# A change to a kernel

A Trainium2 kernel in Tile. Each change is traced through the code before it is run; then its result is given, and at the end why.

## The inputs

From the reference program:

~~~python
kernel_name = 'mk_sandwich_d1_jaxref_r4_7a4c79'
_drawn_inputs = setup_inputs
def setup_inputs(seed: int=0):
    np.random.seed(seed)
    _w = jnp.asarray
    def _L0_attn_setup():
        import jax, jax.numpy as jnp
        import numpy as np
        B, N, D = (8, 256, 256)
        H = 16
        HD = D // H
        key = jax.random.key(seed)
        ks = jax.random.split(key, 5)
        s = 0.02
        return {'x': jax.random.normal(ks[0], (B, N, D), dtype=jnp.float32), 'w_attn': jax.random.normal(ks[1], (D, 3 * D), dtype=jnp.float32) * s, 'b_attn': jnp.zeros((3 * D,), dtype=jnp.float32), 'w_proj': jax.random.normal(ks[2], (D, D), dtype=jnp.float32) * s, 'b_proj': jnp.zeros((D,), dtype=jnp.float32)}
    _L0_attn_in = _L0_attn_setup()
    def _L0_ffn_setup():
        import jax, jax.numpy as jnp
        import numpy as np
        D_IN, D_HID = (256, 1024)
        def _ternary(key, shape):
            return jax.random.randint(key, shape, -1, 2).astype(jnp.float32)
        def _tlin(x, w, s):
            return jnp.einsum('bsi,oi->bso', x, w) * s
        key = jax.random.key(seed)
        ks = jax.random.split(key, 12)
        inv = lambda fan: 1.0 / np.sqrt(fan).astype(np.float32)
        return {'x': jax.random.normal(ks[0], (4, 512, D_IN), dtype=jnp.float32), 'w1_w': _ternary(ks[1], (D_HID, D_IN)), 'w1_s': jax.random.uniform(ks[2], (D_HID,), dtype=jnp.float32) * inv(D_IN), 'w2_w': _ternary(ks[3], (D_HID, D_IN)), 'w2_s': jax.random.uniform(ks[4], (D_HID,), dtype=jnp.float32) * inv(D_IN), 'h1_w': _ternary(ks[5], (D_HID, D_HID)), 'h1_s': jax.random.uniform(ks[6], (D_HID,), dtype=jnp.float32) * inv(D_HID), 'h2_w': _ternary(ks[7], (D_HID, D_HID)), 'h2_s': jax.random.uniform(ks[8], (D_HID,), dtype=jnp.float32) * inv(D_HID), 'w3_w': _ternary(ks[9], (D_IN, D_HID)), 'w3_s': jax.random.uniform(ks[10], (D_IN,), dtype=jnp.float32) * inv(D_HID)}
    _L0_ffn_in = _L0_ffn_setup()
    _d = {'L0_attn_x': _L0_attn_in['x'], 'L0_attn_w_attn': _L0_attn_in['w_attn'], 'L0_attn_b_attn': _L0_attn_in['b_attn'], 'L0_attn_w_proj': _L0_attn_in['w_proj'], 'L0_attn_b_proj': _L0_attn_in['b_proj'], 'L0_ffn_w1_w': _L0_ffn_in['w1_w'], 'L0_ffn_w1_s': _L0_ffn_in['w1_s'], 'L0_ffn_w2_w': _L0_ffn_in['w2_w'], 'L0_ffn_w2_s': _L0_ffn_in['w2_s'], 'L0_ffn_h1_w': _L0_ffn_in['h1_w'], 'L0_ffn_h1_s': _L0_ffn_in['h1_s'], 'L0_ffn_h2_w': _L0_ffn_in['h2_w'], 'L0_ffn_h2_s': _L0_ffn_in['h2_s'], 'L0_ffn_w3_w': _L0_ffn_in['w3_w'], 'L0_ffn_w3_s': _L0_ffn_in['w3_s']}
    _x0 = _d['L0_attn_x']
    _d['L0_attn_x'] = jax.random.normal(jax.random.fold_in(jax.random.key(seed), 1), (1, 4096, 256), dtype=_x0.dtype)
    del _x0
    return _d
def setup_inputs(seed=0):
    import zlib
    import numpy as np
    out = dict(_drawn_inputs(seed))
    spreads = {'L0_attn_b_attn': (0.0, 0.1), 'L0_attn_b_proj': (0.0, 0.1)}
    factors = {}
    for name, (base, spread) in spreads.items():
        noise = np.random.default_rng([zlib.crc32(name.encode()), seed]).standard_normal(out[name].shape)
        drawn = base * np.exp(spread * noise) if base else spread * noise
        out[name] = jnp.asarray(drawn.astype(out[name].dtype))
    for name, factor in factors.items():
        out[name] = (out[name] * factor).astype(out[name].dtype)
    return out
~~~

## The kernel

This version passes the check below.

~~~python
from collections import deque
from contextlib import ExitStack
from itertools import chain, cycle
import concourse.bass as bass
import concourse.tile as tile
from concourse import mybir
from concourse._compat import with_exitstack
from concourse.masks import make_identity
F32 = mybir.dt.float32
F32R = mybir.dt.float32r
AF = mybir.ActivationFunctionType
ALU = mybir.AluOpType
AX = mybir.AxisListType
PSUM = bass.MemoryType.PSUM
P = 128
QB = 512
NT = QB // P
NEG = -1.0e30
EPS = 1e-5
LAG = 2
LEAD = 3
class Background:
    BESIDE = "beside"
    def __init__(self, beside=lambda: None):
        self.work = deque()
        self.beside = beside
    def piece(self, gen):
        done = next(gen, False)
        while done == self.BESIDE:
            self.beside()
            done = next(gen, False)
        return done
    def add(self, name, gen, size, first=False):
        self.work.insert(0 if first else len(self.work), [name, gen, size])
    def step(self):
        while self.work:
            head = self.work[0]
            head[2] = max(head[2] - 1, 0)
            if self.piece(head[1]) is not False:
                return
            self.work.popleft()
    def pace(self, left):
        for _ in range(-(-sum(size for *_, size in self.work) // left)):
            self.step()
    def finish(self, name=None):
        while self.work and (name is None or any(w[0] == name for w in self.work)):
            self.step()
@with_exitstack
def sandwich_kernel(
    ctx: ExitStack,
    tc: tile.TileContext,
    x: bass.AP,
    w_attn: bass.AP,
    b_attn: bass.AP,
    w_proj: bass.AP,
    b_proj: bass.AP,
    w1: bass.AP,
    w1_s: bass.AP,
    w2: bass.AP,
    w2_s: bass.AP,
    h1: bass.AP,
    h1_s: bass.AP,
    h2: bass.AP,
    h2_s: bass.AP,
    w3: bass.AP,
    w3_s: bass.AP,
    out: bass.AP,
):
    nc = tc.nc
    S, D = x.shape
    F = w1.shape[1]
    H = 16
    HD = D // H
    HW = 32
    VW = HD + 1
    G = H // 4
    NB = S // QB
    DC = D // P
    FC = F // P
    SCALE = HD ** -0.5
    const = ctx.enter_context(tc.tile_pool(name="const", bufs=1))
    xpool = ctx.enter_context(tc.tile_pool(name="xpool", bufs=3))
    scratch = ctx.enter_context(
        tc.tile_pool(name="scratch", bufs=1, space=bass.MemoryType.DRAM)
    )
    stat = ctx.enter_context(tc.tile_pool(name="stat", bufs=3))
    def rows(src, j):
        return src[j * QB : (j + 1) * QB, :].rearrange("(t p) d -> p t d", p=P)
    def load_block(j, src=x):
        t = xpool.tile([P, NT, D], F32, tag="x", name=f"x{j}")
        nc.sync.dma_start(out=t, in_=rows(src, j))
        return t
    x1 = [
        scratch.tile([QB, D], F32, tag=f"x1_{j}", name=f"x1_{j}") for j in range(NB)
    ]
    xb = {j: load_block(j) for j in range(2)}
    flag = ctx.enter_context(tc.tile_pool(name="flag", bufs=1)).tile(
        [1, 1], mybir.dt.int32, tag="flag", name="flag"
    )
    sources = {"w1": w1, "w2": w2, "h1": h1, "h2": h2, "w3": w3}
    rounded = {
        key: scratch.tile(list(src.shape), F32, tag=f"r_{key}", name=f"r_{key}")
        for key, src in sources.items()
    }
    ident = const.tile([P, P], F32, tag="ident", name="ident")
    make_identity(nc, ident)
    neghalf = const.tile([P, NT], F32, tag="neghalf", name="neghalf")
    nc.gpsimd.memset(neghalf, -0.5)
    def layernorm_stats(src, mv, t):
        st = stat.tile([P, nc.vector.BN_STATS_DIM], F32, tag="bn", name="bn")
        nc.vector.bn_stats(st, src)
        nc.vector.bn_aggr(mv[:, t, :], st)
    def mean_of(src, mv, t):
        junk = const.tile([P, D], F32, tag="junk", name="junk")
        nc.scalar.activation(
            junk, src, AF.Identity, scale=-1.0 / D, accum_out=mv[:, t, 0:1]
        )
    def spread_of(src, mv, t):
        junk = const.tile([P, D], F32, tag="junk", name="junk")
        nc.scalar.activation(
            junk, src, AF.Square, bias=mv[:, t, 0:1], accum_out=mv[:, t, 1:2]
        )
    def rstd_of(mv):
        ve = stat.tile([P, NT], F32, tag="ve", name="ve")
        nc.gpsimd.tensor_scalar(ve, mv[:, :, 1], 1.0 / D, EPS, ALU.mult, ALU.add)
        rstd = stat.tile([P, NT], F32, tag="rstd", name="rstd")
        nc.gpsimd.tensor_tensor(rstd, ve, neghalf, ALU.pow)
        return rstd
    def shift_and_scale(dst, src, mv, rstd, t, engine):
        engine.tensor_scalar(
            dst, src, mv[:, t, 0:1], rstd[:, t : t + 1], ALU.add, ALU.mult
        )
    def layernorm_rstd(mv):
        n = mv.shape[1]
        ve = stat.tile([P, n], F32, tag=f"ve{n}", name="ve")
        nc.vector.tensor_scalar_add(ve, mv[:, :, 1], EPS)
        rstd = stat.tile([P, n], F32, tag=f"rstd{n}", name="rstd")
        nc.gpsimd.tensor_tensor(rstd, ve, neghalf[:, 0:n], ALU.pow)
        return rstd
    def normalize(dst, src, mv, rstd, t, engine=nc.vector):
        engine.tensor_scalar(
            dst, src, mv[:, t, 0:1], rstd[:, t : t + 1], ALU.subtract, ALU.mult
        )
    pieces = ctx.enter_context(tc.tile_pool(name="pieces", bufs=1))
    def piece(tag, name, dtype=F32):
        return pieces.tile([P, QB], dtype, tag=tag, name=name)
    def weight_pieces(key, tags):
        return {
            (c, o): piece(tag, f"{key}_{c}_{o}", F32R) for (c, o), tag in tags.items()
        }
    spare = [f"{t}{i}" for t in ("wqk", "full", "hi", "lo") for i in range(2)]
    TAGS = {key: {(c, o): spare.pop(0) for c in range(DC) for o in range(2)} for key in ("w1", "w2")}
    for key, at in (("h1", 0), ("h2", FC)):
        TAGS[key] = {(c, o): f"k{at + c}_{o}" for o in range(2) for c in range(FC)}
    def load_pieces(src, tiles):
        for (c, o), t in tiles.items():
            nc.sync.dma_start(
                out=t.bitcast(F32), in_=src[c * P : (c + 1) * P, o * QB : (o + 1) * QB]
            )
    wp = const.tile([P, DC, D], F32, tag="wp", name="wp")
    bp = const.tile([P, D], F32, tag="bp", name="bp")
    weighed = [scratch.tile([G, P, QB], F32, tag=f"av_{j}", name=f"avd_{j}") for j in range(NB)]
    inverse = [scratch.tile([H, QB], F32, tag=f"inv_{j}", name=f"invd_{j}") for j in range(NB)]
    PREP, PROJECT, NORM = 26, 28, 12
    def project(j, room):
        last = j == NB - 1
        xj = load_block(j)
        sums = stat.tile([P, H * QB // P], F32, tag="sums", name=f"sums_{j}")
        heads = weighed[j].rearrange("g (h e) n -> (g h) e n", e=HW)
        nc.sync.dma_start(out=sums, in_=heads[:, HD, :].rearrange("h (a n) -> h a n", a=8))
        for _ in range(5 if 1 < j < NB - 1 else 3):
            yield True
        nc.vector.reciprocal(sums, sums)
        yield True
        nc.sync.dma_start(out=inverse[j].rearrange("h (a n) -> (h a) n", a=8), in_=sums)
        oT, inv = room.features(j)
        for c in range(DC):
            mine = slice(8 * c, 8 * (c + 1))
            nc.sync.dma_start(out=oT[:, c, :], in_=heads[mine, 0:HD, :])
            nc.sync.dma_start(
                out=inv[:, c, :],
                in_=inverse[j][mine, None, :].to_broadcast([8, HD, QB]),
            )
        for _ in range(4):
            yield True
        for c in range(DC):
            nc.gpsimd.tensor_tensor(oT[:, c, :], oT[:, c, :], inv[:, c, :], ALU.mult)
            yield True
        for _ in range(2):
            yield True
        y = room.tokens(j)
        mv = stat.tile([P, NT, 2], F32, tag="mv", name=f"mvy_{j}")
        for half in range(0, NT, 2):
            ps = room.bank(f"py_{j}_{half}").rearrange("p (t f) -> p t f", t=2)
            for t in range(2):
                for c in range(DC):
                    nc.tensor.matmul(
                        ps[:, t, :],
                        lhsT=oT[:, c, (half + t) * P : (half + t + 1) * P],
                        rhs=wp[:, c, :],
                        start=(c == 0),
                        stop=(c == DC - 1),
                    )
                yield Background.BESIDE
            if last:
                nc.vector.tensor_tensor(
                    y[:, half : half + 2, :],
                    ps,
                    bp[:, None, :].to_broadcast([P, 2, D]),
                    ALU.add,
                )
                for t in range(half, half + 2):
                    layernorm_stats(y[:, t, :], mv, t)
            else:
                nc.scalar.copy(y[:, half : half + 2, :], ps)
                nc.gpsimd.tensor_tensor(
                    y[:, half : half + 2, :],
                    y[:, half : half + 2, :],
                    bp[:, None, :].to_broadcast([P, 2, D]),
                    ALU.add,
                )
            yield True
        if not last:
            for t in range(NT):
                mean_of(y[:, t, :], mv, t)
                yield True
                spread_of(y[:, t, :], mv, t)
                yield True
        rstd = (layernorm_rstd if last else rstd_of)(mv)
        for t in range(NT):
            (normalize if last else shift_and_scale)(
                y[:, t, :], y[:, t, :], mv, rstd, t, nc.gpsimd
            )
            nc.gpsimd.tensor_tensor(y[:, t, :], y[:, t, :], xj[:, t, :], ALU.add)
            yield True
        nc.sync.dma_start(out=rows(x1[j], 0), in_=y)
        yield True
    def norm_block(j, room, done):
        xj = xb[j] = load_block(0, x1[j])
        for _ in range(3):
            yield True
        mv = stat.tile([P, NT, 2], F32, tag="mv", name=f"mvf_{j}")
        for t in range(NT):
            layernorm_stats(xj[:, t, :], mv, t)
            yield True
        rstd = layernorm_rstd(mv)
        xh = room.tokens(j)
        for t in range(NT):
            normalize(xh[:, t, :], xj[:, t, :], mv, rstd, t)
        yield True
        pts = [room.bank(f"ptf_{j}_{c}") for c in range(DC)]
        for c in range(DC):
            for t in range(NT):
                nc.tensor.transpose(
                    pts[c][:, t * P : (t + 1) * P], xh[:, t, c * P : (c + 1) * P], ident
                )
        done(pts)
        yield True
    ALL_ENGINES = {
        mybir.EngineType.PE,
        mybir.EngineType.Pool,
        mybir.EngineType.DVE,
        mybir.EngineType.Activation,
        mybir.EngineType.SP,
    }
    def load_scale(pool, src, tag):
        s = pool.tile([P, FC], F32, tag=tag, name=tag)
        nc.gpsimd.dma_start(out=s, in_=src.rearrange("(c p) -> p c", p=P))
        return s
    s1 = load_scale(const, w1_s, "s1")
    s2 = load_scale(const, w2_s, "s2")
    sh1 = load_scale(const, h1_s, "sh1")
    sh2 = load_scale(const, h2_s, "sh2")
    xT0 = [
        const.tile([P, DC, QB], F32R, tag=f"xT0{p}", name=f"xT0{p}") for p in "hl"
    ]
    with ExitStack() as actx:
        aw = actx.enter_context(tc.tile_pool(name="aw", bufs=1))
        kv = actx.enter_context(tc.tile_pool(name="kv", bufs=1))
        wk2 = actx.enter_context(tc.tile_pool(name="wk2", bufs=2))
        wk1 = actx.enter_context(tc.tile_pool(name="wk1", bufs=1))
        qp = actx.enter_context(tc.tile_pool(name="qp", bufs=3))
        ep = actx.enter_context(tc.tile_pool(name="ep", bufs=5))
        ps_s = actx.enter_context(tc.tile_pool(name="ps_s", bufs=2, space=PSUM))
        ps_av = actx.enter_context(tc.tile_pool(name="ps_av", bufs=1, space=PSUM))
        ps_m = actx.enter_context(tc.tile_pool(name="ps_m", bufs=3, space=PSUM))
        def bank(name):
            return ps_m.tile([P, 512], F32, tag="m", name=name)
        def two_banks(name):
            return ps_s.tile([P, 2, QB], F32, tag="s", name=name)
        class Room:
            def bank(self, name):
                return two_banks(name)[:, 0, :]
            def features(self, j):
                return [wk1.tile([P, DC, QB], F32, tag=t, name=f"{t}o_{j}") for t in ("o", "T")]
            def tokens(self, j):
                return wk1.tile([P, NT, D], F32, tag="y", name=f"y_{j}")
        wqk = [piece(f"wqk{d}", f"wqk{d}") for d in range(DC)]
        for d in range(DC):
            nc.scalar.dma_start(out=wqk[d], in_=w_attn[d * P : (d + 1) * P, 0 : 2 * D])
        wv = aw.tile([P, DC, D], F32, tag="wv", name="wv")
        nc.scalar.dma_start(
            out=wv, in_=w_attn[:, 2 * D : 3 * D].rearrange("(c p) f -> p c f", p=P)
        )
        bv = aw.tile([P, DC], F32, tag="bv", name="bv")
        nc.scalar.dma_start(out=bv, in_=b_attn[2 * D : 3 * D].rearrange("(c p) -> p c", p=P))
        bqk = aw.tile([P, 2 * DC], F32, tag="bqk", name="bqk")
        nc.scalar.dma_start(out=bqk, in_=b_attn[0 : 2 * D].rearrange("(s p) -> p s", p=P))
        nc.vector.tensor_scalar(bqk[:, 0:DC], bqk[:, 0:DC], SCALE, None, ALU.mult)
        two = aw.tile([P, 2], F32, tag="two", name="two")
        nc.vector.tensor_reduce(
            two,
            ident.rearrange("p (i pr e) -> p pr i e", i=2, pr=2)[:, :, :, 0:2],
            AX.XY,
            ALU.add,
        )
        identr = aw.tile([P, P], F32R, tag="identr", name="identr")
        nc.vector.tensor_copy(identr, ident)
        ones = [aw.tile([P, P], F32R, tag=f"ones{pr}", name=f"ones{pr}") for pr in range(2)]
        for pr in range(2):
            nc.vector.tensor_copy(ones[pr], two[:, pr : pr + 1].to_broadcast([P, P]))
        nc.scalar.dma_start(out=wp, in_=w_proj.rearrange("(c p) f -> p c f", p=P))
        nc.scalar.dma_start(out=bp, in_=b_proj.partition_broadcast(P))
        mask = aw.tile([P, QB], F32, tag="mask", name="mask")
        nc.gpsimd.memset(mask, 0.0)
        nc.gpsimd.affine_select(
            out=mask[:, QB - P : QB],
            in_=mask[:, QB - P : QB],
            compare_op=ALU.is_ge,
            fill=NEG,
            base=0,
            pattern=[[-1, P]],
            channel_multiplier=1,
        )
        vb, qT, mT = [], {}, {}
        halves_of = {
            (s, j): scratch.tile([H, 2, 2, HD, QB], F32, tag=f"{s}_{j}", name=f"{s}_{j}")
            for s in "kq"
            for j in range(NB)
        }
        def features(j, s, c, engine):
            i = "qk".index(s)
            ps = two_banks(f"p{s}_{j}_{c}")[:, 0, :]
            for d in range(DC):
                nc.tensor.matmul(
                    ps,
                    lhsT=wqk[d][:, i * D + c * P : i * D + (c + 1) * P],
                    rhs=xTs[j][:, d, :],
                    start=(d == 0),
                    stop=(d == DC - 1),
                )
                yield Background.BESIDE
            full = piece(f"full{c % 2}", f"full{s}_{j}_{c}")
            nc.scalar.activation(
                full,
                ps,
                AF.Identity,
                bias=bqk[:, i * DC + c : i * DC + c + 1],
                scale=1.0 if i else SCALE,
            )
            hi = piece(f"hi{c % 2}", f"hi{s}_{j}_{c}")
            engine.tensor_copy(hi.bitcast(F32R), full)
            lo = piece(f"lo{c % 2}", f"lo{s}_{j}_{c}")
            engine.tensor_tensor(lo.bitcast(F32R), full, hi.bitcast(F32R), ALU.subtract)
            for half, part in enumerate((hi, lo)):
                for d in range(2):
                    at = (d, half) if i else (half, d)
                    nc.sync.dma_start(
                        out=halves_of[s, j][8 * c : 8 * (c + 1), at[0], at[1]], in_=part
                    )
        def load_rows(tag, name, key, j, h):
            t = (piece if key == "k" else query)(tag, name, F32R)
            nc.sync.dma_start(
                out=t.bitcast(F32),
                in_=halves_of[key, j][h : h + 2].rearrange("h a b d n -> (h a b d) n"),
            )
            return t
        def query(tag, name, dtype):
            return qp.tile([P, QB], dtype, tag=tag, name=name)
        def queries(j, g):
            qT[j, g] = [
                load_rows(f"q{pr}", f"q{pr}_{j}_{g}", "q", j, 4 * g + 2 * pr) for pr in range(2)
            ]
        chunks = [(n, c) for n in range(G * NB) for c in range(n // G + 1)]
        RING = 2 * NB
        kT, asked = {}, [0]
        def keys(n, c):
            for pr in range(2):
                kT[n, c, pr] = load_rows(
                    f"k{asked[0] % RING}_{pr}", f"k{n}_{c}_{pr}", "k", c, 4 * (n % G) + 2 * pr
                )
            asked[0] += 1
        def ask(n, kt):
            while asked[0] < len(chunks) and chunks[asked[0]][0] <= n + 2:
                if asked[0] >= RING and chunks[asked[0] - RING] >= (n, (kt - 1) // NT):
                    return
                if n >= 2 * G and kt % 2:
                    return
                keys(*chunks[asked[0]])
                if n >= 2 * G:
                    return
        xTs = {}
        def prep(j, engine=nc.gpsimd):
            xj = xb[j] if j in xb else load_block(j)
            for _ in range(3):
                yield True
            mv = stat.tile([P, NT, 2], F32, tag="mv", name=f"mv_{j}")
            ahead = j < 2
            for t in range(NT):
                if ahead:
                    layernorm_stats(xj[:, t, :], mv, t)
                else:
                    mean_of(xj[:, t, :], mv, t)
                    yield True
                    spread_of(xj[:, t, :], mv, t)
                yield True
            v_j = kv.tile([P, NT, H * VW + HD], F32, tag=f"v{j}", name=f"v{j}")
            vb.append(v_j)
            nc.gpsimd.memset(v_j[:, :, H * VW :], 0.0)
            v_heads = v_j[:, :, 0 : H * VW].rearrange("p t (h e) -> p t h e", e=VW)
            nc.gpsimd.memset(v_heads[:, :, :, HD:VW], 1.0)
            rstd = (layernorm_rstd if ahead else rstd_of)(mv)
            for t in range(NT):
                (normalize if ahead else shift_and_scale)(
                    xj[:, t, :], xj[:, t, :], mv, rstd, t, engine
                )
                yield True
            for _ in range(3):
                yield True
            xT = xTs[j] = wk1.tile([P, DC, QB], F32, tag="T", name=f"xT_{j}")
            ps = two_banks(f"pt_{j}")
            for c in range(DC):
                for t in range(NT):
                    nc.tensor.transpose(
                        ps[:, c, t * P : (t + 1) * P], xj[:, t, c * P : (c + 1) * P], ident
                    )
            nc.scalar.copy(xT, ps)
            yield True
            for s in "kq":
                for c in range(DC):
                    yield from features(j, s, c, engine)
                    yield True
            for half in range(0, NT, 2):
                ps = two_banks(f"pv_{j}_{half}")[:, 0, :].rearrange("p (t f) -> p t f", t=2)
                for t in range(2):
                    for c in range(DC):
                        nc.tensor.matmul(
                            ps[:, t, :],
                            lhsT=xT[:, c, (half + t) * P : (half + t + 1) * P],
                            rhs=wv[:, c, :],
                            start=(c == 0),
                            stop=(c == DC - 1),
                        )
                    yield Background.BESIDE
                nc.scalar.copy(
                    v_heads[:, half : half + 2, :, 0:HD],
                    ps.rearrange("p t (h d) -> p t h d", d=HD),
                )
                yield True
        def maxima(j, g):
            mcol = mcols[g % 2]
            neg = stat.tile([P, NT, 4], F32, tag="neg", name=f"neg_{j}_{g}")
            for t in range(NT):
                mx = stat.tile([P, 4, NB], F32, tag="mx", name=f"mx_{j}_{g}_{t}")
                for c in range(j + 1):
                    n = QB if c < j else (t + 1) * P
                    yield [(j, g, t, c, pr, n, mx, neg, mcol) for pr in (1, 0)]
        class MaxUnit:
            def __init__(self, j, g, t, c, pr, n, mx, neg, mcol):
                self.at = j, g, t, c, pr
                self.n, self.mx, self.neg, self.mcol = n, mx, neg, mcol
                self.ps = {h: bank(f"pm_{j}_{g}_{t}_{c}_{h}") for h in (2 * pr, 2 * pr + 1)}
                self.diagonal = c == j
            def products(self):
                j, g, t, c, pr = self.at
                n = self.n
                for i, ps in enumerate(self.ps.values()):
                    r = slice(i * P // 2, (i + 1) * P // 2)
                    nc.tensor.matmul(
                        ps[:, 0:n],
                        lhsT=qT[j, g][pr][r, t * P : (t + 1) * P],
                        rhs=kT[G * j + g, c, pr][r, 0:n],
                        start=True,
                        stop=True,
                    )
            def finish(self):
                j, g, t, c, pr = self.at
                n = self.n
                for h, ps in self.ps.items():
                    if not self.diagonal:
                        nc.vector.tensor_reduce(
                            self.mx[:, h, c : c + 1], ps[:, 0:n], AX.X, ALU.max
                        )
                        continue
                    nc.vector.tensor_tensor_reduce(
                        out=ps[:, 0:n],
                        in0=ps[:, 0:n],
                        in1=mask[:, QB - n : QB],
                        scale=1.0,
                        scalar=-3.0e38,
                        op0=ALU.add,
                        op1=ALU.max,
                        accum_out=self.mx[:, h, c : c + 1],
                    )
                if not (self.diagonal and pr == 0):
                    return False
                neg, mcol = self.neg, self.mcol
                nc.vector.tensor_reduce(
                    neg[:, t, :], self.mx[:, :, 0 : j + 1], AX.X, ALU.max, negate=True
                )
                if t < NT - 1:
                    return False
                high = stat.tile([P, NT, 4], F32R, tag="high", name=f"high_{j}_{g}")
                nc.vector.tensor_copy(high, neg)
                col = mcol.rearrange("p t (i pr e) -> p t pr i e", i=2, pr=2)
                by_pair = [a.rearrange("p t (pr i) -> p t pr i", pr=2) for a in (neg, high)]
                nc.vector.tensor_copy(col[:, :, :, :, 0], by_pair[1])
                nc.vector.tensor_tensor(col[:, :, :, :, 1], *by_pair, ALU.subtract)
                return True
            def to_rows(self):
                j, g = self.at[:2]
                ps = two_banks(f"pmt_{j}_{g}")[:, 0, :]
                for t in range(NT):
                    nc.tensor.matmul(
                        ps[:, t * P : (t + 1) * P],
                        lhsT=self.mcol[:, t, :],
                        rhs=identr,
                        start=True,
                        stop=True,
                    )
                mrow = wk2.tile([P, QB], F32R, tag="mrow", name=f"mrow_{j}_{g}")
                nc.vector.tensor_copy(mrow, ps)
                mT[j, g] = mrow
        class ScoreUnit:
            def __init__(self, j, g, kt, pr, alone=False):
                self.at = j, g, kt, pr
                c, tt = divmod(kt, NT)
                self.k = kT[G * j + g, c, pr][:, tt * P : (tt + 1) * P]
                self.diagonal = c == j
                self.q0 = tt * P if self.diagonal else 0
                name = f"s_{j}_{g}_{kt}_{pr}"
                if alone:
                    self.ps = [bank(f"{name}_{i}") for i in range(2)]
                else:
                    both = ps_s.tile([P, 2, QB], F32, tag="s", name=name)
                    self.ps = [both[:, i, :] for i in range(2)]
                self.sources = [p[:, None, :] for p in self.ps] if alone else [both]
            def products(self):
                j, g, kt, pr = self.at
                for m in range(2):
                    for i in range(2):
                        r = slice(i * P // 2, (i + 1) * P // 2)
                        nc.tensor.matmul(
                            self.ps[i][:, self.q0 :],
                            lhsT=(self.k, ones[pr])[m][r, :],
                            rhs=(qT[j, g][pr], mT[j, g])[m][r, self.q0 :],
                            start=(m == 0),
                            stop=(m == 1),
                        )
            def finish(self):
                j, g, kt, pr = self.at
                q0 = self.q0
                e = ep.tile([P, 2, QB], F32, tag="e", name=f"e_{j}_{g}_{kt}_{pr}")
                at = 0
                for ps in self.sources:
                    n = ps.shape[1]
                    nc.scalar.activation(e[:, at : at + n, q0:], ps[:, :, q0:], AF.Exp)
                    at += n
                if self.diagonal:
                    at = e[:, :, q0 : q0 + P]
                    nc.gpsimd.affine_select(
                        out=at,
                        in_=at,
                        compare_op=ALU.is_ge,
                        fill=0.0,
                        base=0,
                        pattern=[[0, 2], [1, P]],
                        channel_multiplier=-1,
                    )
                return e
        class Values:
            def __init__(self):
                self.queue = deque()
                self.av = None
            def add(self, j, g, kt, q0, es, now):
                self.queue.append((now + LAG, j, g, kt, q0, es))
            def step(self, now):
                if not self.queue or self.queue[0][0] > now:
                    return
                _, j, g, kt, q0, es = self.queue.popleft()
                last = NT * (j + 1) - 1
                if self.av is None:
                    self.av = ps_av.tile([P, QB], F32, tag="av", name=f"av_{j}_{g}")
                for h in range(4):
                    o = (4 * g + h) * VW
                    nc.tensor.matmul(
                        self.av[h * HW : (h + 1) * HW, q0:],
                        lhsT=vb[kt // NT][:, kt % NT, o : o + HW],
                        rhs=es[h // 2][:, h % 2, q0:],
                        start=(kt == 0),
                        stop=(kt == last),
                    )
                if kt == last:
                    av_sb = wk1.tile([P, QB], F32, tag="av_sb", name=f"av_sb_{j}_{g}")
                    nc.scalar.copy(av_sb, self.av)
                    self.av = None
                    nc.sync.dma_start(out=weighed[j][g], in_=av_sb)
                    if g == G - 1 and j < NB - 1:
                        bg.add(("project", j), project(j, room), PROJECT)
        mcols = [aw.tile([P, NT, P], F32R, tag=f"mcol{i}", name=f"mcol{i}") for i in range(2)]
        for mcol in mcols:
            nc.gpsimd.memset(mcol.bitcast(F32), 0.0)
        PW = 256
        fit = aw.tile([P, PW], F32, tag="fit", name="fit")
        nc.gpsimd.memset(fit, 1.0)
        def halve_weights():
            places = [
                (key, (slice(c * P, (c + 1) * P), slice(o, o + PW)))
                for key, src in sources.items()
                for c in range(src.shape[0] // P)
                for o in range(0, src.shape[1], PW)
            ]
            loaded, done = deque(), deque()
            def load(key, at):
                w = wk2.tile([P, PW], F32, tag="wc", name="wc")
                nc.sync.dma_start(out=w, in_=sources[key][at])
                loaded.append(w)
            def store():
                key, at, hi = done.popleft()
                nc.sync.dma_start(out=rounded[key][at], in_=hi.bitcast(F32))
            load(*places[0])
            yield True
            for n, (key, at) in enumerate(places):
                if done:
                    store()
                if n + 1 < len(places):
                    load(*places[n + 1])
                w = loaded.popleft()
                hi = wk2.tile([P, PW], F32R, tag="wh", name="wh")
                nc.gpsimd.tensor_copy(hi, w)
                nc.gpsimd.tensor_tensor(w, w, hi, ALU.subtract)
                nc.gpsimd.tensor_scalar(w, w, 0.0, None, ALU.is_equal)
                nc.gpsimd.tensor_tensor(fit, fit, w, ALU.mult)
                done.append((key, at, hi))
                yield True
            store()
        def count_low():
            col = stat.tile([P, 1], F32, tag="col", name="col")
            nc.vector.tensor_reduce(col, fit, AX.X, ALU.add)
            ps = two_banks("pcol")[:, 0, :]
            nc.tensor.transpose(ps[0:1, 0:P], col, ident)
            total = stat.tile([1, 1], F32, tag="total", name="total")
            nc.vector.tensor_reduce(total, ps[0:1, 0:P], AX.X, ALU.add)
            nc.vector.tensor_scalar(flag, total, float(P * PW), None, ALU.is_lt)
        bg = Background(lambda: unit_beside())
        halving = halve_weights()
        actx.enter_context(tc.manual_schedule(engines=ALL_ENGINES))
        room = Room()
        def first_features(pts):
            for c in range(DC):
                hi, lo = (t[:, c, :] for t in xT0)
                nc.scalar.copy(hi, pts[c])
                nc.vector.tensor_tensor(lo, pts[c], hi, ALU.subtract)
        items = [(j, g) for j in range(NB) for g in range(G)]
        count = [NT * (j + 1) for j, g in items]
        first = [sum(count[:n]) for n in range(len(items) + 1)]
        stream = (pair for item in items for pair in maxima(*item))
        rows_due = deque()
        def issue(unit):
            unit.products()
            done = unit.finish()
            if done is True:
                rows_due.append((now + 4, unit))
            return done
        def rows_of(limit):
            while rows_due and rows_due[0][0] <= limit:
                rows_due.popleft()[1].to_rows()
        ahead, begun_pair, item = [], [], (0, 0)
        def unit_beside():
            j, g = item
            if not begun_pair and 1 <= j < NB - 1 and g < G - 1 and len(ahead) < NT:
                begun_pair.extend(next(stream))
                ahead.append(1)
            if begun_pair:
                issue(MaxUnit(*begun_pair.pop(0)))
        values = Values()
        W = {}
        alone = cycle((False, False, True))
        issued = now = 0
        ps = two_banks("pb")[:, 0, 0:D]
        for c in range(DC):
            nc.tensor.matmul(
                ps,
                lhsT=bv[:, c : c + 1].to_broadcast([P, P]),
                rhs=wp[:, c, :],
                start=(c == 0),
                stop=(c == DC - 1),
            )
        nc.vector.tensor_tensor(bp, bp, ps, ALU.add)
        for j in range(2):
            work = prep(j, (nc.vector, nc.gpsimd)[j])
            while bg.piece(work) is not False:
                pass
            if j == 0:
                for n in range(2):
                    queries(*items[n])
                    keys(*chunks[n])
        while issued < first[1] + LEAD:
            for args in next(stream):
                issue(MaxUnit(*args))
            issued += 1
        rows_of(now + 4)
        for n, (j, g) in enumerate(items):
            if n + 2 < len(items):
                queries(*items[n + 2])
            if g == G - 1 and j + 2 < NB:
                bg.finish(("prep", j + 2))
            if (j, g) == (NB - 2, 0):
                for key in ("w1", "w2"):
                    W[key] = weight_pieces(key, TAGS[key])
                    load_pieces(rounded[key], W[key])
            if (j, g) == (NB - 1, G - 2):
                for _ in halving:
                    pass
                bg.add(("norm", 0), norm_block(0, room, first_features), NORM)
            if (j, g) == (NB - 1, G - 1):
                W["h1"] = weight_pieces("h1", TAGS["h1"])
                load_pieces(rounded["h1"], W["h1"])
            item = j, g
            if g == G - 1:
                issued += len(ahead)
                ahead.clear()
            begun = issued
            goal = min(first[min(n + 2, len(items))] + LEAD, first[-1])
            for kt in range(count[n]):
                ask(n, kt)
                if (g, kt) == (0, 2) and j + 2 < NB:
                    bg.add(("prep", j + 2), prep(j + 2), PREP)
                due = begun + (goal - begun) * (kt + 1) // count[n] - issued
                pairs = [next(stream) for _ in range(due)]
                issued += due
                es = []
                if pairs:
                    issue(MaxUnit(*pairs[0][0]))
                es = [
                    issue(ScoreUnit(j, g, kt, pr, not pairs and next(alone)))
                    for pr in range(2)
                ]
                if pairs:
                    issue(MaxUnit(*pairs[0][1]))
                values.step(now + 1)
                for pair in pairs[1:]:
                    for args in pair:
                        issue(MaxUnit(*args))
                now += 2
                values.add(j, g, kt, max(kt - NT * j, 0) * P, es, now - 1)
                rows_of(now)
                bg.pace(count[n] - kt + count[n] * max(G - 2 - g, 0))
                if j > 0 and kt % 4 == 2 and kt < NT * j:
                    next(halving, None)
            rows_of(now + 2)
            if n == len(items) - 2:
                count_low()
        while values.queue:
            values.step(now)
            now += 1
        bg.finish()
    def feed_forward(halves):
        parts = 2 if halves else 1
        with ExitStack() as fctx:
            fw = fctx.enter_context(tc.tile_pool(name="fw", bufs=1))
            f1 = fctx.enter_context(tc.tile_pool(name="f1", bufs=1))
            f2 = fctx.enter_context(tc.tile_pool(name="f2", bufs=2))
            hp = fctx.enter_context(tc.tile_pool(name="hp", bufs=2 if halves else 3))
            ps_f = fctx.enter_context(tc.tile_pool(name="ps_f", bufs=6, space=PSUM))
            ps_t = fctx.enter_context(tc.tile_pool(name="ps_t", bufs=2, space=PSUM))
            fctx.enter_context(tc.manual_schedule(engines=ALL_ENGINES))
            def single(ap):
                return ap.bitcast(F32R) if halves else ap
            class Room:
                def bank(self, name):
                    return ps_t.tile([P, QB], F32, tag="t", name=f"{name}_{parts}")
                def features(self, j):
                    return [
                        t for i in range(parts, 3) for t in activations(DC, f"oi{i}_{parts}")
                    ]
                def tokens(self, j):
                    return f1.tile([P, NT, D], F32, tag="y", name=f"yn_{j}_{parts}")
            s3 = fw.tile([P, D], F32, tag="s3", name=f"s3_{parts}")
            nc.gpsimd.dma_start(out=s3, in_=w3_s.partition_broadcast(P))
            w3_r = fw.tile([P, FC, D], F32R, tag="w3", name=f"w3_{parts}")
            w3_sb = w3_r.bitcast(F32)
            room, bg = Room(), Background()
            if halves:
                tiles = {**W, "h2": weight_pieces("h2", TAGS["h2"])}
                load_pieces(rounded["h2"], tiles["h2"])
            nc.sync.dma_start(
                out=w3_sb, in_=(rounded if halves else sources)["w3"].rearrange("(c p) f -> p c f", p=P)
            )
            def weights(key, oc, kc):
                if halves:
                    at = slice(oc % 4 * P, (oc % 4 + 1) * P)
                    return [tiles[key][c, oc // 4][:, at] for c in range(kc)]
                w = f2.tile([P, FC, P], F32, tag="raw", name=f"{key}_{oc}")
                src = sources[key][:, oc * P : (oc + 1) * P]
                nc.sync.dma_start(out=w[:, 0:kc, :], in_=src.rearrange("(c p) f -> p c f", p=P))
                return [w[:, c, :] for c in range(kc)]
            def activations(n, name):
                return [
                    (f1 if halves and n == DC else hp).tile(
                        [P, n, QB], F32, tag=f"h{n}{p}", name=f"{name}{p}"
                    )
                    for p in "hl"[:parts]
                ]
            def settle(dst, c, full):
                if halves:
                    hi, lo = (single(d[:, c, :]) for d in dst)
                    nc.vector.tensor_copy(hi, full)
                    nc.vector.tensor_tensor(lo, full, hi, ALU.subtract)
            def chunk(dst, c, name):
                if not halves:
                    return dst[0][:, c, :]
                return f2.tile([P, QB], F32, tag="full", name=name)
            xTs = {}
            def keep_features(j):
                def done(pts):
                    xT = xTs[j] = activations(DC, f"xTf{parts}_{j}")
                    for c in range(DC):
                        nc.scalar.copy(single(xT[0][:, c, :]), pts[c])
                        if halves:
                            nc.vector.tensor_tensor(
                                single(xT[1][:, c, :]),
                                pts[c],
                                single(xT[0][:, c, :]),
                                ALU.subtract,
                            )
                return done
            def linear(key, ocs, src, kc, name, late=0):
                banks = [ps_f.tile([P, QB], F32, tag="f", name=f"{name}_{oc}") for oc in ocs]
                ws = [weights(key, oc, kc) for oc in ocs]
                for cs in filter(len, (range(kc - late), range(kc - late, kc))):
                    for ps, w in zip(banks, ws):
                        for c in cs:
                            for i, part in enumerate(src):
                                nc.tensor.matmul(
                                    ps,
                                    lhsT=w[c],
                                    rhs=single(part[:, c, :]),
                                    start=(c == 0 and i == 0),
                                    stop=(c == kc - 1 and i == parts - 1),
                                )
                        if cs.stop == kc:
                            yield ps
            xTs[0] = [t.bitcast(F32) for t in xT0]
            if not halves:
                xTs[0] = activations(DC, "xTf0")
                nc.vector.tensor_tensor(xTs[0][0], *xT0, ALU.add)
            due = []
            def leave(j, y, mv, ts, rstd):
                for i, t in enumerate(range(ts.start, ts.stop)):
                    nc.vector.tensor_scalar(
                        y[:, t, :], y[:, t, :], mv[:, t, 0:1], rstd[:, i : i + 1],
                        ALU.subtract, ALU.mult,
                    )
                    (nc.vector if (j, t) == (NB - 1, NT - 1) else nc.gpsimd).tensor_tensor(
                        y[:, t, :], y[:, t, :], xb[j][:, t, :], ALU.add
                    )
                nc.sync.dma_start(
                    out=out[j * QB + ts.start * P : j * QB + ts.stop * P, :].rearrange(
                        "(t p) d -> p t d", p=P
                    ),
                    in_=y[:, ts, :],
                )
            for j in range(NB):
                xT = xTs[j]
                ha = activations(FC, f"ha{parts}_{j}")
                if j == 1:
                    bg.add("project", project(NB - 1, room), PROJECT)
                for oc in range(FC):
                    za, = linear("w1", [oc], xT, DC, f"za{parts}_{j}")
                    zb, = linear("w2", [oc], xT, DC, f"zb{parts}_{j}")
                    sl = f2.tile([P, QB], F32, tag="sl", name=f"sl{parts}_{j}_{oc}")
                    nc.scalar.activation(sl, za, AF.Silu, scale=s1[:, oc : oc + 1])
                    h = chunk(ha, oc, f"fa{parts}_{j}_{oc}")
                    nc.vector.scalar_tensor_tensor(
                        h, zb, s2[:, oc : oc + 1], sl, ALU.mult, ALU.mult
                    )
                    settle(ha, oc, h)
                    bg.step()
                if j + 1 < NB:
                    bg.add("norm", norm_block(j + 1, room, keep_features(j + 1)), NORM)
                src = ha
                for layer, (key, sc) in enumerate((("h1", sh1), ("h2", sh2))):
                    hb = activations(FC, f"hb{parts}_{j}_{layer}")
                    ahead = 3 if halves and layer == 0 else 1
                    name = f"z{parts}_{j}_{layer}"
                    for oc, z in enumerate(
                        chain(
                            linear(key, range(ahead), src, FC, name, 3 if ahead > 1 else 0),
                            *(linear(key, [oc], src, FC, name) for oc in range(ahead, FC)),
                        )
                    ):
                        h = chunk(hb, oc, f"fb{parts}_{j}_{layer}_{oc}")
                        nc.scalar.activation(h, z, AF.Gelu, scale=sc[:, oc : oc + 1])
                        settle(hb, oc, h)
                        for _ in range(1 + 2 * (j == 1)):
                            bg.step()
                    src = hb
                bg.finish()
                y = f1.tile([P, NT, D], F32, tag="yf", name=f"yf{parts}_{j}")
                mv = stat.tile([P, NT, 2], F32, tag="mv", name=f"mvo{parts}_{j}")
                def outputs(ts, late=0):
                    banks = {t: ps_f.tile([P, QB], F32, tag="f", name=f"pyf{parts}_{j}_{t}") for t in ts}
                    for cs in filter(len, (range(FC - late), range(FC - late, FC))):
                        for t, ps in banks.items():
                            for c in cs:
                                for i, part in enumerate(src):
                                    nc.tensor.matmul(
                                        ps[:, 0:D],
                                        lhsT=single(part[:, c, t * P : (t + 1) * P]),
                                        rhs=(w3_r if halves else w3_sb)[:, c, :],
                                        start=(c == 0 and i == 0),
                                        stop=(c == FC - 1 and i == parts - 1),
                                    )
                            if cs.stop == FC:
                                yield t, ps
                for t, ps in chain(outputs(range(2), 2), *(outputs([t]) for t in range(2, NT))):
                    nc.vector.tensor_tensor(y[:, t, :], ps[:, 0:D], s3, ALU.mult)
                    layernorm_stats(y[:, t, :], mv, t)
                    if j == NB - 1:
                        one = slice(t, t + 1)
                        due.append((j, y, mv, one, layernorm_rstd(mv[:, one, :])))
                        while len(due) > (t < NT - 1):
                            leave(*due.pop(0))
                if j < NB - 1:
                    leave(j, y, mv, slice(0, NT), layernorm_rstd(mv))
    low = nc.values_load(flag, min_val=0, max_val=1)
    with tc.If(low < 1) as either:
        feed_forward(True)
    with either.Else():
        feed_forward(False)
def kernel(**inputs):
    import numpy as np
    import concourse.bacc as bacc
    from concourse.bass_utils import run_bass_kernel_spmd
    def given(name):
        return np.asarray(inputs["L0_" + name])
    x = given("attn_x")
    arrays = {
        "x": x.reshape(x.shape[-2:]),
        "w_attn": given("attn_w_attn"),
        "b_attn": given("attn_b_attn"),
        "w_proj": given("attn_w_proj"),
        "b_proj": given("attn_b_proj"),
    }
    for n in ("w1", "w2", "h1", "h2", "w3"):
        arrays[n + "_t"] = given(f"ffn_{n}_w").T
        arrays[n + "_s"] = given(f"ffn_{n}_s")
    arrays = {f"in_{k}_dram": np.ascontiguousarray(v) for k, v in arrays.items()}
    nc = bacc.Bacc("TRN2", target_bir_lowering=False, num_devices=1)
    args = [
        nc.dram_tensor(k, v.shape, mybir.dt.from_np(v.dtype), kind="ExternalInput").ap()
        for k, v in arrays.items()
    ]
    args.append(nc.dram_tensor("out_0_dram", x.shape[-2:], F32, kind="ExternalOutput").ap())
    with tile.TileContext(nc) as tc:
        sandwich_kernel(tc, *args)
    r = run_bass_kernel_spmd(nc, [arrays], core_ids=[0])
    return r.results[0]["out_0_dram"].reshape(x.shape)
~~~

## The check

Each version is built for the chip and then run in the instruction-level simulator with its race detector on. The run must end, and the outputs must be finite and agree with the reference within bounds. A version can fail by a data race, a semaphore race, a deadlock, NaN or inf, wrong values, a read of memory that it has not written, or a refusal by the build. The simulator fills memory that was never written with NaN and refuses most reads of bytes that still belong to an earlier tile. Tile gives a tile its slot at its first write; tiles of one tag take their slots in the order in which the code first writes them, while other ready work may be reordered; a deadlock over slots is found when the kernel is built. The race detector takes semaphore waits and drains, with what follows from them, as order. Queue order serves between TensorE's matmuls and transposes, except in the row-tile case below; on another engine it does not order a compute instruction's write after an earlier compute instruction's read, whatever the distance. It also counts as data races, when nothing orders them, two engines on one PSUM bank and 32-partition quadrant, reads included; two matmuls from different row tiles of one tiling mode into one bank and quadrant; and two Pool instructions in which different Q7 cores both read or both write the same 16 partitions, the cores being counted from each operand's start partition. A wait on an engine's compute instruction covers its earlier compute instructions. Most reads of SBUF or PSUM bytes last written under another tensor's name are refused, padding included.

## Change 1, to the kernel above

~~~diff
--- before.py
+++ after.py
@@ -235,10 +235,14 @@
             yield True
         nc.sync.dma_start(out=rows(x1[j], 0), in_=y)
         yield True
-    def norm_block(j, room, done):
-        xj = xb[j] = load_block(0, x1[j])
-        for _ in range(3):
-            yield True
+    def norm_block(j, room, done, early=None):
+        if early is None:
+            xb[j] = load_block(0, x1[j])
+            for _ in range(3):
+                yield True
+        else:
+            xb[j] = early
+        xj = xb[j]
         mv = stat.tile([P, NT, 2], F32, tag="mv", name=f"mvf_{j}")
         for t in range(NT):
             layernorm_stats(xj[:, t, :], mv, t)
@@ -248,6 +252,8 @@
         for t in range(NT):
             normalize(xh[:, t, :], xj[:, t, :], mv, rstd, t)
         yield True
+        if early is not None:
+            yield True
         pts = [room.bank(f"ptf_{j}_{c}") for c in range(DC)]
         for c in range(DC):
             for t in range(NT):
@@ -874,6 +880,8 @@
             for j in range(NB):
                 xT = xTs[j]
                 ha = activations(FC, f"ha{parts}_{j}")
+                if j + 1 < NB:
+                    early = load_block(0, x1[j + 1])
                 if j == 1:
                     bg.add("project", project(NB - 1, room), PROJECT)
                 for oc in range(FC):
@@ -888,7 +896,8 @@
                     settle(ha, oc, h)
                     bg.step()
                 if j + 1 < NB:
-                    bg.add("norm", norm_block(j + 1, room, keep_features(j + 1)), NORM)
+                    norm = norm_block(j + 1, room, keep_features(j + 1), early)
+                    bg.add("norm", norm, NORM, first=True)
                 src = ha
                 for layer, (key, sc) in enumerate((("h1", sh1), ("h2", sh2))):
                     hb = activations(FC, f"hb{parts}_{j}_{layer}")
~~~

### Trace

1. The hunks, in order.
   - `norm_block` gains `early=None`. With a tile given, it skips the load and its three yields. It touches `xpool` tag `x` (3 slots) and `xb[j]`.
   - One extra `yield True` before the transposes when `early` is given.
   - In `feed_forward`, `early = load_block(0, x1[j + 1])` is placed at the top of each trip j < NB-1, on the SP queue.
   - The norm generator is now added with `first=True`, so it stands ahead of whatever is in `bg.work`. This touches the order of `project(NB - 1)` against `norm_block(2)` in trip j = 1, and tags that both use, among them `y`, `t`, `h2h`, `h2l`.
   - Sizes: S = 4096, so NB = 8. D = 256, so DC = 2. FC = 8.

2. Is x1[j+1] written before it is read early? x1[0..6] are stored by `project` during attention and emitted before the feed-forward. x1[7] is stored by `project(NB - 1)`, which runs in trip 1 and is completed by that trip's `bg.finish()`. Its early load is emitted in trip 6. The store at `nc.sync.dma_start(out=rows(x1[j], 0), in_=y)` precedes every read in the code, and Tile tracks the dependency.

3. Do the three `x` slots suffice?
   - Trip 0: xb[0] is live and early x1[1] takes a second slot.
   - Trip 1: early x1[2] takes the third. `project(7)` then loads x7 as a fourth tile, and it needs xb[0]'s slot. The last reader of xb[0] is `leave(0, ...)`, emitted at the end of trip 0, before it.
   - Trip 2: early x1[3] needs the slot of `x7` or of xb[1], last read in `project(7)` and in `leave(1, ...)`, also emitted earlier.
   - Trip 6: xb[6] and early x1[7], with xb[5] already left.
   
   No tile waits on a reader that stands later. The `x` tag closes.

4. Is `xb[j + 1]` set before `leave` reads it? `xb[j] = early` runs when the generator starts in trip j, and `bg.finish()` guarantees that it has run. `leave(j, ...)` reads xb[j] only, so the name is right.

5. Where does `project(7)` stand when the norm jumps ahead of it? `bg` is empty at the start of trip 1, because trip 0 ended with `bg.finish()`. The w1/w2 loop calls `bg.step()` eight times. With j = NB-1 the first wait is three yields.
   - Step 1: loads of xj and `sums`, first yield. Steps 2 and 3: the other two.
   - Step 4: `reciprocal`, yield.
   - Step 5: the store to `inverse`, then `oT, inv = room.features(j)`, the four DMAs into them, and the first of four yields.
   - Steps 6, 7, 8: the second, third and fourth yields.
   
   After the loop `project` is suspended with oT and inv written by DMA and not yet read. Its `y = room.tokens(j)` has not been reached.

6. Could tag `y` be caught between the two? The norm's xh takes `y` first, and its readers, the transposes, are emitted before the norm ends. `project`'s y comes later. That tag closes.

7. Which buffers hold oT and inv in the halves branch? `features` is `for i in range(parts, 3) for t in activations(DC, ...)`. With parts = 2 there is one trip, i = 2, and `activations` returns two tiles, for p in "hl". The pool is `f1 if halves and n == DC`, with `bufs=1`, and the tags are `h2h` and `h2l`. So oT is the only slot of `h2h` and inv the only slot of `h2l`.

8. What does the norm write when it finishes? `keep_features(2)` runs `xT = xTs[j] = activations(DC, ...)`: the same tags `h2h` and `h2l`, with one slot each. Its first write is `nc.scalar.copy(single(xT[0][:, c, :]), pts[c])`. Before the change `project` was always exhausted before the norm began, so oT's last reader stood before this copy.

9. The order now, run by hand. Trip 1 calls `bg.step()` three times per oc (`1 + 2 * (j == 1)`). The norm with `early` has four stat yields, one after normalize, the extra one, and one after `done(pts)`.
   - oc 0: stats 0, 1, 2.
   - oc 1: stats 3, normalize, the extra yield.
   - oc 2: the first step emits the transposes and `done(pts)`, which holds the ACT copy into xT of block 2. The second step finds the norm exhausted, pops it and resumes `project`, whose mult of oT with c = 0 is emitted. The third step emits c = 1.
   - oc 3: two waiting yields, then y and the matmuls with `lhsT=oT[:, c, ...]`.
   
   The ACT copy must therefore claim `h2h` while oT still has reads and writes ahead of it in the code: the Pool mults and the PE matmuls of both halves.

10. Could the scheduler move those PE matmuls ahead of the copy? `manual_schedule(engines=ALL_ENGINES)` covers this region. Even without relying on its exact effect, the data show a circle. oT is released only after `project`'s matmuls. Those write `room.bank(...)`, tag `t` of `ps_t`, which has `bufs=2`. The norm's `pts` are two tiles of that tag, first written earlier, so they hold both slots. They are freed only after `nc.scalar.copy(..., pts[c])` and the subtract into xT[1]. That copy waits for `h2h`, which oT holds.
    
    The circle is: copy → release of oT → project's matmuls → release of a `t` bank → copy. No order of ready work opens it, since tiles of tag `t` are first written in code order.

11. The queues stop behind this circle. On ACT the Gelu evacuations for oc 3 onward stand behind the blocked copy, and the linear matmuls need the `f` banks and the activations they deliver.

12. Is the other branch affected? With halves false, `activations` uses `hp` with `bufs=3` on `h2h`: xT of block 1, oT and inv fill three slots. xT of block 2 needs the slot of block 1's xT, whose last readers are the w1/w2 matmuls already emitted. That branch is clear of this circle, but the halves branch is built as well, and `low < 1` selects it for ternary weights.

13. Does trip 0 or a later trip meet a fault first? In trips 0 and 2 to 6 `bg` is empty when the norm is added, so `first=True` changes nothing. Block j's xT was last read by the w1/w2 loop, emitted before. Only trip 1 has a suspended `project`.

14. Weighing. The early load, the `x` slots and the `y` tag hold. The queue jump makes block 2's features claim the single `h2h` slot while `project(7)`'s oT is live, and oT cannot be retired without the PSUM banks that the blocked copy must free. This does not depend on timing, and it is met when slots are assigned, before any value is computed. The forecast is a deadlock over slots found at the build.

Verdict before the run: it deadlocks (chance of passing: 3 in 100).

### Result

The version deadlocked.

~~~text
DeadlockException: Deadlock detected!
Tile x7_22008 (needed by I-22009, InstDMACopy from kernel.py::91) is waiting for a slot of tag 'x' of pool 'xpool' (bufs=3); all of that tag's slots are held by x0_19678, x0_21381, x0_21990.
Tile sl2_1_6_22110 (needed by I-22111, InstActivation from kernel.py::891) is waiting for a slot of tag 'sl' of pool 'f2' (bufs=2); all of that tag's slots are held by sl2_1_4_22071, sl2_1_5_22094.
Tile z2_1_0_0_22134 (needed by I-22137, InstMatmult from kernel.py::851) is waiting for a slot of tag 'f' of pool 'ps_f' (bufs=6); all of that tag's slots are held by za2_1_6_22100, za2_1_7_22116, zb2_1_4_22066, zb2_1_5_22089, zb2_1_6_22105, zb2_1_7_22121.
If the tiles on a line above must be live at the same time, raise bufs= for their tag or give some of them another tag.
  line 975, in kernel: with tile.TileContext(nc) as tc:
~~~

## Trying a fix

`x7_22008` is `project(7)`'s load in trip 1. Tag `x` has `bufs=3`, held by block 0 (`x0_19678`) and the early loads of trips 0 and 1 (`x0_21381`, `x0_21990`). Step 3 frees block 0 too soon: `feed_forward(False)` also reads `xb[0]` in `leave`. Blocks 1 and 2 are read only after `project`, so four tiles are live. The blocked SP load holds back `sums`, so `reciprocal` stops DVE, then the `sl` and `f` slots run out. The early-load line set this off. A fourth slot costs 4 KiB per partition while attention's pools total about 207 KiB, so here trip 1 is made to load after `project`. `first=True` must go too: it brings step 10's circle, and without it the norm follows `project`.

~~~diff
--- before.py
+++ after.py
@@ -882,5 +882,5 @@
                 ha = activations(FC, f"ha{parts}_{j}")
                 if j + 1 < NB:
-                    early = load_block(0, x1[j + 1])
+                    early = load_block(0, x1[j + 1]) if j != 1 else None
                 if j == 1:
                     bg.add("project", project(NB - 1, room), PROJECT)
@@ -898,5 +898,5 @@
                 if j + 1 < NB:
                     norm = norm_block(j + 1, room, keep_features(j + 1), early)
-                    bg.add("norm", norm, NORM, first=True)
+                    bg.add("norm", norm, NORM)
                 src = ha
                 for layer, (key, sc) in enumerate((("h1", sh1), ("h2", sh2))):
~~~

Trip 1 holds blocks 0, 1 and `x7`; block 2 then takes `x7`'s slot, as in the passing kernel. In trips 2 to 6 block 0, block j and the early block fill three slots, the last one freed by the preceding `leave`, whose inputs stand earlier on SP. `oT` is retired before the norm's features. The remaining risk is the early load waiting at the head of SP in either branch, but nothing it waits for stands behind it. Chance of passing: 91 in 100.

The patched version passed the check.

The run confirms that the two lines together close the build's deadlock; neither was tested alone, and the patched version was not run on a chip. It cures the fault for the check, giving up trip 1's early load and the norm's queue jump. Reloading block 0 in both branches would be another way to free the slot; it was not tried. "Blocks 1 and 2 are read only after `project`" is false of both: trip 0's norm reads block 1, and with `first=True` the norm of block 2 reads it while `project` is suspended. The count of four stands, because the last reads of both blocks come after `project`'s load of `x7`.

## Why change 1 failed

A tile's release depends on all its accessors, and both branches are traced. Later norms rebind only `xb[1]` to `xb[7]`, so block 0's tile stays the same for both. Before the change two slots were enough beside it: `project(NB - 1)` was done with its block before the load of `x1[2]`, and `bg`'s order kept `oT` clear of the next features.

On a chip. The build stops while the instructions are being ordered, so no program exists and nothing reaches a chip.

The trace in hindsight. The outcome was reached by a wrong cause. Step 3 is false: "The last reader of xb[0] is `leave(0, ...)`, emitted at the end of trip 0". The Else branch's `leave(0, ...)` comes later. Step 14 repeats it: "the `x` slots and the `y` tag hold"; the `x` slots do not.

The circle of steps 5 to 10 recounts correctly: eight steps leave `project` after its DMAs into oT, and the norm's copy comes at oc 2. It is likely real, but the message shows the build stuck earlier, with `project` at its first load. It was not run alone, and the patched version lacks it, since the norm again follows `project`.

To carry over. When a load is hoisted in a body traced for both If and Else, count the tag's slots with every tile that the other branch still reads. A tile loaded before the If can occupy its slot throughout the first branch.
